# Transformer layer with rotary causal attention and scaled gated feed-forward

A Trainium2 kernel in raw Bass, and a series of changes to it. Each change is traced through the code, then its result is given.

The kernel normalises eight 128-row tiles of `x`, projects them to q, k and v, applies a rotary embedding, runs causal attention in two passes (row maxima, then exponentials), projects and adds the residual, and ends with a tanh-based gated feed-forward. Before any instruction is emitted, `plan_steps` simulates all steps and fixes each engine's order and the PSUM banks that the tensor steps take. Each engine then walks its own list in `order[...]`, and the order between engines comes only from counting semaphores such as `qk_done`, `qk_biased` and `scale_in`. Most work buffers have two slots indexed by `n % 2`, guarded by waits on the step two earlier. Tensor steps also wait, through `former` and `emptied`, until the previous reader of their bank has finished.

## The inputs

The reference program's inputs, by name, type and shape:

~~~text
L0_attn_x: float32 [1, 1024, 256]
L0_attn_Wq: float32 [256, 256]
L0_attn_bq: float32 [256]
L0_attn_Wk: float32 [256, 256]
L0_attn_bk: float32 [256]
L0_attn_Wv: float32 [256, 256]
L0_attn_bv: float32 [256]
L0_attn_Wo: float32 [256, 256]
L0_attn_bo: float32 [256]
L0_ffn_gate_w: float32 [256, 768]
L0_ffn_up_w: float32 [256, 768]
L0_ffn_down_w: float32 [768, 256]
L0_ffn_gate_scale: float32 [768]
L0_ffn_up_scale: float32 [768]
L0_ffn_down_scale: float32 [256]
~~~

## The kernel

This version passes the check below. Parts that the changes do not touch are left out, as marked.

~~~python
import numpy as np
import concourse.bass as bass
from concourse import mybir
from concourse.alu_op_type import AluOpType as ALU
from contextlib import ExitStack
P = 128
PATIENCE = {}
FAVOUR = {}
STACKS_BY_DVE = [4 * t for t in range(8)]
COS_BY_DVE = []
SPREAD_BY_DVE = []
MAX_AHEAD = 3
ROUND_AT = 60000.0
SECOND_PASS = list(range(8))
class Plan:
    HOP, HOP_TO_PE = 200.0, 290.0
    HOP_SAME = 80.0
    def __init__(self, patience, favour):
        self.steps, self.last = {}, {}
        self.patience, self.favour = patience, favour
    def add(self, step, engine, ns, after=(), banks=0, keeps=False, frees=None, late=0.0):
        kind = step[0]
        after = [a for a in after if a is not None]
        if kind in self.last:
            after.append(self.last[kind])
        self.steps[step] = (engine, ns, after, banks, frees, late)
        self.last[kind] = step
    @staticmethod
    def choose(bank_free, banks, t):
        if banks == 2:
            pairs = [(max(t, bank_free[b][0], bank_free[b + 1][0]), b) for b in range(0, 8, 2)
                     if b in bank_free and b + 1 in bank_free]
            return [min(pairs)[1], min(pairs)[1] + 1] if pairs else None
        singles = [(max(t, bank_free[b][0]), b ^ 1 in bank_free, b) for b in bank_free]
        return [min(singles)[2]] if singles else None
    def solve(self):
        steps = self.steps
        behind, users = {}, {k: [] for k in steps}
# ... lines 39 to 57 left out
        while ready:
# ... lines 59 to 86 left out
            end[k] = t + ns + late
            if frees is not None:
                for b in held.pop(frees):
                    bank_free[b] = (end[k] + self.HOP, k)
            for u in users[k]:
                todo[u] -= 1
                if not todo[u]:
                    ready.add(u)
        return order, banks_of, former, max(end.values())
def plan_steps(T, TC, NG, G, FK, C, units, pieces, exps, first_piece, first_exp, first_pv, weight_pieces):
    p = Plan(PATIENCE, FAVOUR)
    NC = T // TC
    def at(kind, n):
        return (kind, n) if n >= 0 else None
    def by_stack(n):
        return ("stack_dve" if n in STACKS_BY_DVE else "stack_act", n)
    all_stacks = [by_stack(n) for n in range(4 * T)]
    for t in range(T):
        p.add(("x_in", t), f"dma_x{t}", 2700.0 + 1500.0 * min(t, 4))
    for i in range(4):
        p.add(("w_in", i), f"dma_w{i}", 4300.0 + 1500.0 * i)
    for i in range(3):
        p.add(("turn_w", i), "tensor", 700.0, [("w_in", i)], banks=1)
        p.add(("w_copy", i), "scalar", 478.0, [("turn_w", i)], frees=("turn_w", i))
    p.add(("turn_w", 3), "tensor", 430.0, [("w_in", 3)], banks=1)
    p.add(("w_copy", 3), "scalar", 478.0, [("turn_w", 3), ("w_copy", 2)], frees=("turn_w", 3))
    for t in range(T):
        p.add(("stats", t), "vector", 335.0, [("x_in", t), at("mean", t - 2)])
        p.add(("mean", t), "vector", 80.0, [("stats", t), at("xn", t - 2)])
        p.add(("eps", t), "vector", 65.0, [("mean", t)])
        p.add(("power", t), "gpsimd", 464.0, [("eps", t)])
        p.add(("xn", t), "vector", 323.0, [("power", t), at("turn_xn", t - 2)])
        p.add(("bo", t), "gpsimd", 687.0, [("xn", t), at("bo", t - 1)])
        p.add(("turn_xn", t), "tensor", 220.0, [("xn", t)], banks=1)
        p.add(("xn_copy", t), "scalar", 264.0, [("turn_xn", t), at("v", t - 4)], frees=("turn_xn", t))
        p.add(("qk", t), "tensor", 1710.0, [("xn_copy", t), ("w_copy", 1)], banks=1)
        p.add(("bias", t), "vector", 600.0, [("qk", t), at("rope", t - 2)], frees=("qk", t))
        p.add(("v", t), "tensor", 860.0, [("qk", t), ("w_copy", 2)], banks=1)
        p.add(("bias_v", t), "vector", 335.0, [("v", t)], frees=("v", t))
        cos_dve = t in COS_BY_DVE
        if cos_dve:
            p.add(("rope_cos", t), "vector", 600.0, [("bias", t), at("rope_sum", t - 2)])
        p.add(("rope", t), "gpsimd", 1700.0 if cos_dve else 2830.0, [("bias", t), at("rope_sum", t - 2)])
        p.add(("rope_sum", t), "vector", 600.0, [("rope", t), ("rope_cos", t) if cos_dve else None, at("rest", t - 2)])
        spread = t in SPREAD_BY_DVE
# ... lines 132 to 144 left out
    N = len(weight_pieces)
# ... lines 146 to 153 left out
    for u, (c, g) in enumerate(units):
        stacks = [by_stack(n) for n in range(4 * TC * (c + 1))]
        for m, (_, _, _, w, _) in enumerate(pieces[u]):
            n = first_piece[u] + m
            p.add(("max", u, m), "tensor", w / 2.4 + 3.0,
                  [*stacks, flat(pieces, first_piece, n - 1, "max"),
                   flat(pieces, first_piece, n - MAX_AHEAD, "taken")], banks=1)
            p.add(("taken", u, m), "vector", w / 0.96 + 70.0, [("max", u, m), at("neg", u - 2)], frees=("max", u, m))
        p.add(("neg", u), "vector", 520.0, [("taken", u, len(pieces[u]) - 1), at("shift", u - 2)])
        p.add(("shift", u), "tensor", 150.0, [("neg", u)], banks=1)
        p.add(("shift_copy", u), "scalar", 478.0, [("shift", u), at("shift_in", u - 2)], frees=("shift", u))
        p.add(("shift_in", u), "sync", 200.0, [("shift_copy", u)], late=2300.0)
    for v, u in enumerate(SECOND_PASS):
        c, g = units[u]
        for m, (j, pair, q0) in enumerate(exps[v]):
            e, n = first_exp[v] + m, first_pv[v] + j
            p.add(("score", v, m), "tensor", 2 * (C - q0) / 2.4 + 6.0,
                  [("shift_in", u), flat(exps, first_exp, e - 1, "score"),
                   flat(exps, first_exp, e - 2, "exp")], banks=2)
            p.add(("exp", v, m), "scalar", 2 * (C - q0) / 1.2 + 51.0,
                  [("score", v, m), flat([e[::2] for e in exps], first_pv, n - 2, "pv")], frees=("score", v, m))
            if pair == 1:
                if j >= TC * c:
                    p.add(("mask", v, j), "gpsimd", 600.0, [("exp", v, m)])
                p.add(("pv", v, j), "tensor", 940.0 * (C - q0) / C,
                      [("exp", v, m), ("mask", v, j) if j >= TC * c else None,
                       ("bias_v", TC * (c + 1) - 1), ("o_copy", v - 1) if v and j == 0 else None],
                      banks=1 if j == 0 else 0)
        p.add(("o_copy", v), "scalar", 478.0, [("pv", v, exps[v][-1][0]), at("turn_o", v - 2)], frees=("pv", v, 0))
        p.add(("turn_o", v), "tensor", 440.0, [("o_copy", v), ("turn_w", 3)], banks=1)
        p.add(("norm", v), "vector", 630.0, [("turn_o", v), at("norm", v - 1)], frees=("turn_o", v))
    for t in range(T):
        c = t // TC
        p.add(("turn_attn", t), "tensor", 220.0, [("norm", chunk_done(units, c) - 1), *all_stacks], banks=1)
        p.add(("attn_copy", t), "scalar", 264.0, [("turn_attn", t), at("project", t - 2)], frees=("turn_attn", t))
        p.add(("project", t), "tensor", 880.0, [("attn_copy", t), ("w_copy", 3)], banks=1)
        p.add(("resid", t), "vector", 335.0, [("project", t), ("bo", T - 1)], frees=("project", t))
        p.add(("stats2", t), "vector", 335.0, [("resid", t), at("mean2", t - 2)])
        p.add(("mean2", t), "vector", 80.0, [("stats2", t), at("xn2", t - 2)])
# ... lines 193 to 217 left out
    return p.solve()
def chunk_done(units, c):
    return max(v for v, u in enumerate(SECOND_PASS) if units[u][0] == c) + 1
def flat(lists, first, n, kind):
    if n < 0:
        return None
    u = max(i for i in range(len(lists)) if first[i] <= n)
    if kind == "pv":
        return (kind, u, n - first[u])
    return (kind, u, n - first[u])
def build(nc, x, Wq, bq, Wk, bk, Wv, bv, Wo, bo, gate_w, up_w, down_w, gate_scale, up_scale,
          down_scale, cos_t, sin_t, causal, ident, out):
    fp32, bf16, fp32r, i32 = mybir.dt.float32, mybir.dt.bfloat16, mybir.dt.float32r, mybir.dt.int32
    ACT = mybir.ActivationFunctionType
    AX = mybir.AxisListType
    S, E = x.shape[1], x.shape[2]
    H, D = 16, 16
    F = gate_w.shape[1]
    T = S // P
    EK = E // P
    FK = F // P
    C = 512
    NC = S // C
    TC = C // P
    G = 4
    NG = H // G
    SCALE = 1.0 / float(np.sqrt(D))
    STACK = 6 * D
    ROWS = STACK + 2
    X_LOADS = [(0, 1), (1, 2), (2, 4), (4, T)]
# ... lines 248 to 267 left out
    WP = 384
# ... lines 269 to 275 left out
    with ctx:
        def sb(name, shape, dt=fp32, scope=ctx):
            return scope.enter_context(nc.sbuf_tensor(name, shape, dt))
        def sem(name):
            return ctx.enter_context(nc.semaphore(name))
# ... lines 281 to 284 left out
        probs = sb("probs", [P, 2, G, C])
        wo_t = sb("wo_t", [P, EK, E])
        w_gate = sb("w_gate", [P, EK, F], fp32r)
        w_up = sb("w_up", [P, EK, F], fp32r)
        w_down = sb("w_down", [P, FK, E], fp32r)
        causal_sb = sb("causal_sb", [P, C])
        ident_sb = sb("ident_sb", [P, P])
        ident_bf = sb("ident_bf", [P, P], bf16)
        ones_row = sb("ones_row", [2, S], bf16)
        bo_bc = sb("bo_bc", [P, E])
        down_bc = sb("down_bc", [P, E])
        gate_col = sb("gate_col", [P, FK])
        up_col = sb("up_col", [P, FK])
        half_gate = sb("half_gate", [P, FK])
        half_gu = sb("half_gu", [P, FK])
# ... lines 300 to 306 left out
        max_junk = sb("max_junk", [P, 4, C], bf16)
        stats = sb("stats", [P, 2, 6])
        mean_var = sb("mean_var", [P, 2, 2])
        var_eps = sb("var_eps", [P, 2, 1])
        rstd = sb("rstd", [P, 2, 1])
        stats2 = sb("stats2", [P, 2, 6])
        mean_var2 = sb("mean_var2", [P, 2, 2])
        var_eps2 = sb("var_eps2", [P, 2, 1])
        rstd2 = sb("rstd2", [P, 2, 1])
        minus_half = sb("minus_half", [P, 1])
        inv_sum = sb("inv_sum", [P, 2, TC, G])
        loaded = ExitStack()
        w_in = sb("w_in", [P, 4, EK, E], scope=loaded)
        loaded.close()
        attn_s = sb("attn_s", [P, T, E])
        o_sb = sb("o_sb", [P, 2, C])
        early = ExitStack()
        def sa(name, shape, dt=fp32):
            return sb(name, shape, dt, early)
        w_t = sa("w_t", [P, EK, 3 * E])
        bias_bc = sa("bias_bc", [P, 3 * E])
        cos_sb = sa("cos_sb", [P, T, D])
        sin_sb = sa("sin_sb", [P, T, D])
        xn = sa("xn", [P, 2, E])
        xn_t = sa("xn_t", [P, 4, EK, P])
        qk = sa("qk", [P, 2, 2 * E])
        qk_cos = sa("qk_cos", [P, 2, 2 * E])
        qk_sin = sa("qk_sin", [P, 2, 2 * E])
        qk_rot = sa("qk_rot", [P, 2, 2 * E])
        rest = sa("rest", [P, 2, 2 * E])
        parts = sa("parts", [P, 2, 2 * H, 6, D], bf16)
        early.close()
        attn_t = sb("attn_t", [P, 2, EK, P])
        xn2 = sb("xn2", [P, 2, E])
        xh = sb("xh", [P, EK, C], fp32r)
        xl = sb("xl", [P, EK, C], fp32r)
        tanh_sb = sb("tanh_sb", [P, 2, C])
        gated = sb("gated", [P, 2, C])
        fuse = sb("fuse", [P, 2, C])
# ... lines 346 to 349 left out
        ps = ctx.enter_context(nc.psum_tensor("ps", [P, 8, C], fp32))
        x_in = [sem(f"x_in{n}") for n in range(len(X_LOADS))]
        qkv_w_in = [sem(f"qkv_w_in{i}") for i in range(3)]
        wo_in, bias_in, rope_in = sem("wo_in"), sem("bias_in"), sem("rope_in")
        ident_in, mask_in, scale_in, bo_in, ones_in = (sem("ident_in"), sem("mask_in"), sem("scale_in"),
                                                       sem("bo_in"), sem("ones_in"))
        raw_in = [sem(f"raw_in{i}") for i in range(2)]
        shift_in = [sem(f"shift_in{u}") for u in range(len(units))]
        stored = [sem(f"stored{k}") for k in range(2 * NC)]
        half_set, ones_set, v_pads_set, ident_ready = (sem("half_set"), sem("ones_set"), sem("v_pads_set"),
                                                       sem("ident_ready"))
        w_turned, w_copied = sem("w_turned"), sem("w_copied")
        stats_ready, mean_ready, stats2_ready, mean2_ready = (sem("stats_ready"), sem("mean_ready"),
                                                              sem("stats2_ready"), sem("mean2_ready"))
        var_ready, rstd_ready, xn_ready, bo_added = sem("var_ready"), sem("rstd_ready"), sem("xn_ready"), sem("bo_added")
        xn_turned, xn_copied, qk_done, v_done = sem("xn_turned"), sem("xn_copied"), sem("qk_done"), sem("v_done")
# ... lines 366 to 388 left out
        piece_width = [min(WP, w_dst[m].shape[2] - c0) for m, _, c0 in weight_pieces]
        def heads(buf, n, side):
            return buf[:, n % 2, side * E:(side + 1) * E].rearrange("p (h d) -> p h d", d=D)
        def blocks(n, side, which):
            return parts[:, n % 2, side * H:(side + 1) * H, which[side], :]
        def spread(src, dst):
            return src if dst.shape[2] == 1 else src.to_broadcast(dst.shape)
        def one(buf, n, side):
            return heads(buf, n, side).unsqueeze(2)
        def stack_copy(n):
            t, b = divmod(n, 4)
            return ((q_stack, k_stack)[b // 2][0:STACK, 8 * (b % 2):8 * (b % 2) + 8, t * P:(t + 1) * P],
                    ps[0:STACK, banks_of["turn_stack", n][0], :].bitcast(bf16).rearrange("p (h s) -> p h s", h=8))
        def dve_stacks(tiles):
            return len([n for n in STACKS_BY_DVE if n < 4 * tiles])
        @block.sync
        def _(sp):
            for n, (t0, t1) in enumerate(X_LOADS):
                sp.dma_start(x_sb[:, t0:t1, :], x[0, t0 * P:t1 * P, :].rearrange("(t p) e -> p t e", p=P)
                             ).then_inc(x_in[n], 16)
                if n < 3:
                    sp.dma_start(w_in[:, n, :, :], (Wq, Wk, Wv)[n].rearrange("(b p) e -> p b e", p=P)
                                 ).then_inc(qkv_w_in[n], 16)
            sp.dma_start(w_in[:, 3, :, :], Wo.rearrange("(b p) e -> p b e", p=P)).then_inc(wo_in, 16)
            sp.dma_start(causal_sb[:, :], causal).then_inc(mask_in, 16)
            sp.wait_ge(ones_set, 1)
            sp.dma_start(k_stack[STACK:ROWS, :, :],
                         ones_row[:, :].unsqueeze(1).to_broadcast([2, H, S])).then_inc(ones_in, 16)
            for step in order["sync"]:
                kind, n = step
                if kind == "raw":
                    m, kt, c0 = weight_pieces[n]
                    if n >= 2:
                        sp.wait_ge(piece_rounded, n - 1)
                    sp.dma_start(w_raw[:, n % 2, 0:piece_width[n]],
                                 (gate_w, up_w, down_w)[m][kt * P:(kt + 1) * P, c0:c0 + piece_width[n]]
                                 ).then_inc(raw_in[n % 2], 16)
                elif kind == "shift_in":
                    c, g = units[n]
                    sp.wait_ge(shift_copied, n + 1)
                    for p in range(2):
                        sp.dma_start(q_stack[STACK + p:STACK + p + 1, g * G:(g + 1) * G, c * C:(c + 1) * C],
                                     max_rows[p * G:(p + 1) * G, n % 2, :]).then_inc(shift_in[n], 16)
                elif kind == "store":
                    t = 2 * n
                    sp.wait_ge(out_ready, n + 1)
                    sp.dma_start(out[0, t * P:(t + 2) * P, :].rearrange("(t p) e -> p t e", p=P),
                                 out_sb[:, n % 2, :, :]).then_inc(stored[n], 16)
            for s in stored:
                sp.wait_ge(s, 16)
        @block.gpsimd
        def _(pool):
            nc.gpsimd.memset(minus_half[:, :], -0.5).then_inc(half_set, 1)
            pool.wait_ge(half_set, 1)
            nc.gpsimd.memset(ones_row[:, :], 1.0).then_inc(ones_set, 1)
            pool.wait_ge(ones_set, 1)
            for step in order["gpsimd"]:
                kind, n = step[:2]
                if kind == "power":
                    pool.wait_ge(var_ready, n + 1)
                    nc.gpsimd.tensor_tensor(rstd[:, n % 2, :], var_eps[:, n % 2, :], minus_half[:, :],
                                            ALU.pow).then_inc(rstd_ready, 1)
                elif kind == "bo":
                    if n == 0:
                        pool.wait_ge(bo_in, 16)
                    pool.wait_ge(xn_ready, n + 1)
                    nc.gpsimd.tensor_tensor(x_sb[:, n, :], x_sb[:, n, :], bo_bc[:, :], ALU.add).then_inc(bo_added, 1)
                elif kind == "rope":
                    if n == 0:
                        pool.wait_ge(rope_in, 32)
                    pool.wait_ge(qk_biased, n + 1)
                    if n >= 2:
# ... lines 461 to 478 left out
                elif kind == "round":
                    raw, e = w_raw[:, n % 2, 0:piece_width[n]], w_exp[:, n % 2, 0:piece_width[n]]
                    pool.wait_ge(magic_ready, n + 1)
                    nc.gpsimd.tensor_tensor(raw, raw, e, ALU.add).then_inc(piece_cut, 1)
                    pool.wait_ge(piece_cut, 2 * n + 1)
                    nc.gpsimd.tensor_tensor(raw, raw, e, ALU.subtract).then_inc(piece_cut, 1)
                elif kind == "rounded":
                    m, kt, c0 = weight_pieces[n]
# ... lines 487 to 507 left out
                elif kind == "out":
                    pool.wait_ge(scaled_done, n + 1)
                    if n >= 2:
                        pool.wait_ge(stored[n - 2], 16)
                    nc.gpsimd.tensor_tensor(out_sb[:, n % 2, :, :], scaled[:, n % 2, :, :],
                                            x_sb[:, 2 * n:2 * n + 2, :], ALU.add).then_inc(out_ready, 1)
        @block.scalar
        def _(act):
            act.dma_start(ident_sb[:, :], ident).then_inc(ident_in, 16)
            for i, b in enumerate((bq, bk, bv)):
                act.dma_start(bias_bc[:, i * E:(i + 1) * E],
                              b.rearrange("(a n) -> a n", a=1).to_broadcast([P, E])).then_inc(bias_in, 16)
            act.dma_start(cos_sb[:, :, :], cos_t.rearrange("(t p) d -> p t d", p=P)).then_inc(rope_in, 16)
            act.dma_start(sin_sb[:, :, :], sin_t.rearrange("(t p) d -> p t d", p=P)).then_inc(rope_in, 16)
            act.dma_start(bo_bc[:, :], bo.rearrange("(a n) -> a n", a=1).to_broadcast([P, E])).then_inc(bo_in, 16)
            act.dma_start(down_bc[:, :], down_scale.rearrange("(a n) -> a n", a=1).to_broadcast([P, E])).then_inc(scale_in, 16)
            act.dma_start(gate_col[:, :], gate_scale.rearrange("(a p) -> p a", p=P),
                          allow_slow_non_contiguous=True).then_inc(scale_in, 16)
            act.dma_start(up_col[:, :], up_scale.rearrange("(a p) -> p a", p=P),
                          allow_slow_non_contiguous=True).then_inc(scale_in, 16)
            act.wait_ge(ident_in, 16)
            nc.scalar.copy(ident_bf[:, :], ident_sb[:, :]).then_inc(ident_ready, 1)
            for step in order["scalar"]:
                kind, n = step[:2]
                if kind == "w_copy":
                    act.wait_ge(w_turned, n + 1)
                    dst = w_t[:, :, n * E:(n + 1) * E] if n < 3 else wo_t[:, :, :]
                    nc.scalar.copy(dst, ps[:, banks_of["turn_w", n][0], :].rearrange("p (k f) -> p k f", k=EK)
                                   ).then_inc(w_copied, 1)
                elif kind == "xn_copy":
# ... lines 538 to 560 left out
                elif kind == "exp":
# ... lines 562 to 564 left out
                    b0, b1 = banks_of["score", v, m]
                    act.wait_ge(scored, first_exp[v] + m + 1)
                    if k >= 2:
                        act.wait_ge(pv_done, k - 1)
                    nc.scalar.activation(probs[:, k % 2, 2 * pair:2 * pair + 2, q0:C],
                                         ps[:, b0:b1 + 1:b1 - b0, q0:C], ACT.Exp, scale=SCALE).then_inc(exp_done, 1)
                elif kind == "shift_copy":
                    act.wait_ge(shift_turned, n + 1)
                    if n >= 2:
                        act.wait_ge(shift_in[n - 2], 32)
                    nc.scalar.copy(max_rows[:, n % 2, :],
                                   ps[0:2 * G, banks_of["shift", n][0], 0:C // 2].bitcast(bf16)).then_inc(shift_copied, 1)
                elif kind == "o_copy":
                    act.wait_ge(pv_done, first_pv[n + 1])
                    if n >= 2:
                        act.wait_ge(o_turned, n - 1)
                    nc.scalar.copy(o_sb[:, n % 2, :], ps[:, banks_of["pv", n, 0][0], :]).then_inc(o_copied, 1)
                elif kind == "attn_copy":
                    act.wait_ge(attn_turned, n + 1)
# ... lines 584 to 603 left out
                elif kind == "fh":
                    act.wait_ge(fuse_done, n + 1)
                    if n >= 2:
                        act.wait_ge(down_done, n - 1)
                    nc.scalar.copy(fh[:, n % 2, :], fuse[:, n % 2, :]).then_inc(fh_ready, 1)
        @block.vector
        def _(dve):
            n_steps = [0]
            def then_wait(ins):
                n_steps[0] += 1
                ins.then_inc(dve_step, 1)
                dve.wait_ge(dve_step, n_steps[0])
            nc.vector.memset(v_ones[:, :, :, D + 1:32], 0.0)
            nc.vector.memset(v_ones[:, :, :, D:D + 1], 1.0).then_inc(v_pads_set, 1)
            for step in order["vector"]:
                kind, n = step[:2]
                if kind == "stats":
                    dve.wait_ge(x_in[[t1 > n for _, t1 in X_LOADS].index(True)], 16)
                    if n >= 2:
                        dve.wait_ge(mean_ready, n - 1)
                    nc.vector.bn_stats(stats[:, n % 2, :], x_sb[:, n, :]).then_inc(stats_ready, 1)
                elif kind == "mean":
                    dve.wait_ge(stats_ready, n + 1)
                    if n >= 2:
                        dve.wait_ge(xn_ready, n - 1)
                    nc.vector.bn_aggr(mean_var[:, n % 2, :], stats[:, n % 2, :]).then_inc(mean_ready, 1)
                elif kind == "eps":
                    dve.wait_ge(mean_ready, n + 1)
                    nc.vector.tensor_scalar(var_eps[:, n % 2, :], mean_var[:, n % 2, 1:2], 1e-5, None, ALU.add).then_inc(var_ready, 1)
                elif kind == "xn":
                    dve.wait_ge(rstd_ready, n + 1)
# ... lines 635 to 638 left out
                elif kind == "bias":
                    if n == 0:
                        dve.wait_ge(bias_in, 48)
                    dve.wait_ge(qk_done, n + 1)
                    if n >= 2:
# ... lines 644 to 646 left out
                elif kind == "bias_v":
                    dve.wait_ge(v_done, n + 1)
                    nc.vector.tensor_tensor(v_ones[:, n, :, 0:D],
                                            ps[:, banks_of["v", n][0], 0:E].rearrange("p (h d) -> p h d", d=D),
                                            bias_bc[:, 2 * E:3 * E].rearrange("p (h d) -> p h d", d=D), ALU.add).then_inc(v_biased, 1)
                elif kind == "rope_cos":
                    dve.wait_ge(qk_biased, n + 1)
# ... lines 654 to 684 left out
                elif kind == "exponent":
# ... lines 686 to 689 left out
                    nc.vector.tensor_scalar(w_exp[:, n % 2, 0:w].bitcast(i32), w_raw[:, n % 2, 0:w].bitcast(i32),
                                            0x7F800000, None, ALU.bitwise_and).then_inc(exponent_ready, 1)
                elif kind == "magic":
                    w = piece_width[n]
# ... lines 694 to 724 left out
                elif kind == "neg":
# ... lines 726 to 733 left out
                    top = top.rearrange("p (t h) -> p t h", h=G)
                    then_wait(nc.vector.tensor_scalar(neg_max[:, i, :, 0, :], top, -1.0, None, ALU.mult))
                    nc.vector.scalar_tensor_tensor(neg_max[:, i, :, 1, :], top, -1.0, neg_max[:, i, :, 0, :],
                                                   ALU.mult, ALU.subtract).then_inc(neg_ready, 1)
# ... lines 738 to 761 left out
                elif kind == "eps2":
                    dve.wait_ge(mean2_ready, n + 1)
                    nc.vector.tensor_scalar(var_eps2[:, n % 2, :], mean_var2[:, n % 2, 1:2], 1e-5, None, ALU.add).then_inc(var2_ready, 1)
                elif kind == "xn2":
                    dve.wait_ge(rstd2_ready, n + 1)
# ... lines 767 to 770 left out
                elif kind == "xl":
                    c, i = divmod(n, TC)
                    dve.wait_ge(xh_ready, n + 1)
                    nc.vector.tensor_tensor(xl[:, :, i * P:(i + 1) * P],
                                            ps[:, banks_of["turn_xn2", n][0], 0:EK * P].rearrange("p (k s) -> p k s", k=EK),
                                            xh[:, :, i * P:(i + 1) * P].bitcast(fp32), ALU.subtract).then_inc(xl_ready, 1)
                elif kind == "gated":
                    dve.wait_ge(tanh_done, n + 1)
                    if n >= 2:
                        dve.wait_ge(fuse_done, n - 1)
                    nc.vector.scalar_tensor_tensor(gated[:, n % 2, :], tanh_sb[:, n % 2, :], 1.0,
                                                   ps[:, banks_of["gate", n][0], :], ALU.add, ALU.mult).then_inc(gated_done, 1)
                elif kind == "fuse":
                    it = n % FK
                    if n == 0:
                        then_wait(nc.vector.tensor_tensor(half_gu[:, :], half_gate[:, :], up_col[:, :], ALU.mult))
                    dve.wait_ge(up_done, n + 1)
                    dve.wait_ge(gated_done, n + 1)
                    if n >= 2:
                        dve.wait_ge(fl_ready, n - 1)
                    nc.vector.scalar_tensor_tensor(fuse[:, n % 2, :], gated[:, n % 2, :], half_gu[:, it:it + 1],
                                                   ps[:, banks_of["up", n][0], :], ALU.mult, ALU.mult).then_inc(fuse_done, 1)
                elif kind == "scaled":
                    c, b = divmod(n, 2)
                    dve.wait_ge(down_done, FK * (c + 1))
                    if n >= 2:
                        dve.wait_ge(out_ready, n - 1)
                    nc.vector.tensor_tensor(scaled[:, b, :, :],
                                            ps[:, banks_of["down", FK * c][b], :].rearrange("p (t e) -> p t e", t=2),
                                            down_bc[:, :].unsqueeze(1).to_broadcast([P, 2, E]), ALU.mult).then_inc(scaled_done, 1)
                if step == ("bias", 0):
                    dve.wait_ge(scale_in, 48)
                    then_wait(nc.vector.tensor_scalar(half_gate[:, :], gate_col[:, :], 0.5, None, ALU.mult))
        @block.tensor
        def _(pe):
            empties = {"w_copy": w_copied, "xn_copy": xn_copied, "bias": qk_biased,
                       "bias_v": v_biased, "shift_copy": shift_copied, "o_copy": o_copied, "norm": normed,
                       "attn_copy": attn_copied, "resid": resid_done, "xl": xl_ready, "gated": gated_done,
                       "fuse": fuse_done,
                       "scaled": scaled_done}
            def emptied(step):
                if step[0] == "taken":
                    return max_taken, first_piece[step[1]] + step[2] + 1
                if step[0] == "exp":
                    return exp_done, first_exp[step[1]] + step[2] + 1
                if step[0] == "stack_dve":
                    return stack_dve, len([n for n in STACKS_BY_DVE if n <= step[1]])
                if step[0] == "stack_act":
                    return stack_act, step[1] + 1 - len([n for n in STACKS_BY_DVE if n <= step[1]])
                return empties[step[0]], step[1] + 1
            for step in order["tensor"]:
                kind, n = step[:2]
                bank = banks_of.get(step, [None])
                for last_user in former.get(step, []):
                    if last_user:
                        pe.wait_ge(*emptied(last_user))
                if kind == "turn_w":
                    if n == 0:
                        pe.wait_ge(ident_in, 16)
                    pe.wait_ge(qkv_w_in[n] if n < 3 else wo_in, 16)
                    for k in range(EK):
                        for b in range(EK):
                            o = (k * EK + b) * P
# ... lines 834 to 870 left out
                elif kind == "max":
# ... lines 872 to 879 left out
                    nc.tensor.matmul(ps[:, bank[0], 0:w], q_stack[0:STACK, g * G + h, t * P:(t + 1) * P],
                                     k_stack[0:STACK, g * G + h, k0:k0 + w], start=True, stop=True).then_inc(max_scored, 1)
                elif kind == "shift":
                    pe.wait_ge(neg_ready, n + 1)
# ... lines 884 to 887 left out
                elif kind == "score":
# ... lines 889 to 891 left out
                    if m == 0:
                        if v == 0:
                            pe.wait_ge(ones_in, 16)
                        pe.wait_ge(shift_in[SECOND_PASS[v]], 32)
                    for i in range(2):
                        h = g * G + 2 * pair + i
# ... lines 898 to 922 left out
                elif kind == "turn_attn":
                    if n == 0:
                        if dve_stacks(T):
                            pe.wait_ge(stack_dve, dve_stacks(T))
                        pe.wait_ge(stack_act, 4 * T - dve_stacks(T))
                    pe.wait_ge(normed, chunk_done(units, n // TC))
                    for k in range(EK):
                        last = nc.tensor.transpose(ps[:, bank[0], k * P:(k + 1) * P], attn_s[:, n, k * P:(k + 1) * P], ident_sb[:, :])
# ... lines 931 to 944 left out
                elif kind in ("gate", "up"):
# ... lines 946 to 949 left out
                    if kind == "gate" and n == 0:
                        pe.wait_ge(piece_rounded, len(weight_pieces))
                    w, done = (w_gate, gate_done) if kind == "gate" else (w_up, up_done)
                    for k in range(EK):
# ... lines 954 to 969 left out
_INS = ['L0_attn_x', 'L0_attn_Wq', 'L0_attn_bq', 'L0_attn_Wk', 'L0_attn_bk', 'L0_attn_Wv', 'L0_attn_bv',
        'L0_attn_Wo', 'L0_attn_bo', 'L0_ffn_gate_w', 'L0_ffn_up_w', 'L0_ffn_down_w', 'L0_ffn_gate_scale',
        'L0_ffn_up_scale', 'L0_ffn_down_scale']
def _constants():
    S, D, C = 1024, 16, 512
    pos = np.arange(S, dtype=np.float32)[:, None]
    theta = np.repeat(-np.arange(0, D, 2, dtype=np.float32) / np.float32(D), 2)
    angles = pos * np.power(np.float32(10000.0), theta)[None, :]
    sign = np.where(np.arange(D) % 2 == 0, -1.0, 1.0).astype(np.float32)
    causal = np.zeros((P, C), np.float32)
    causal[:, C - P:] = np.where(np.arange(P)[None, :] > np.arange(P)[:, None], -3.0e38, 0.0)
    return {"cos": np.cos(angles), "sin": np.sin(angles) * sign, "causal": causal,
            "ident": np.eye(P, dtype=np.float32)}
def kernel(**inputs):
# ... lines 984 to 987 left out
    for name, a in [(n, inputs[n]) for n in _INS] + list(_constants().items()):
        a = np.ascontiguousarray(a)
        arrays[f"in_{name}_dram"] = a
        args.append(nc.dram_tensor(f"in_{name}_dram", a.shape, mybir.dt.from_np(a.dtype), kind="ExternalInput").ap())
    out = nc.dram_tensor("out_0_dram", (1, 1024, 256), mybir.dt.float32, kind="ExternalOutput").ap()
# ... lines 993 to 996 left out
~~~

## The check

Each version is built for the chip and then run in the instruction-level simulator with its race detector on. The run must end, and the outputs must be finite and agree with the reference within bounds. A version can fail by a data race (a PSUM bank conflict among them), a semaphore race, a deadlock, NaN or inf, wrong values, a read of memory that it has not written, or a refusal by the build. The simulator fills memory that was never written with NaN and refuses most reads of bytes that still belong to an earlier tile.

## Change 1, to the kernel above

~~~diff
--- before.py
+++ after.py
@@ -9,6 +9,7 @@
 STACKS_BY_DVE = [4 * t for t in range(8)]
 COS_BY_DVE = []
 SPREAD_BY_DVE = []
+WARM_UP = 8
 MAX_AHEAD = 3
 ROUND_AT = 60000.0
 SECOND_PASS = list(range(8))
@@ -290,6 +291,8 @@
         causal_sb = sb("causal_sb", [P, C])
         ident_sb = sb("ident_sb", [P, P])
         ident_bf = sb("ident_bf", [P, P], bf16)
+        warm = sb("warm", [P, C], bf16)
+        exp_of_zero = sb("exp_of_zero", [1, 1])
         ones_row = sb("ones_row", [2, S], bf16)
         bo_bc = sb("bo_bc", [P, E])
         down_bc = sb("down_bc", [P, E])
@@ -356,6 +359,7 @@
         raw_in = [sem(f"raw_in{i}") for i in range(2)]
         shift_in = [sem(f"shift_in{u}") for u in range(len(units))]
         stored = [sem(f"stored{k}") for k in range(2 * NC)]
+        warm_set = sem("warm_set")
         half_set, ones_set, v_pads_set, ident_ready = (sem("half_set"), sem("ones_set"), sem("v_pads_set"),
                                                        sem("ident_ready"))
         w_turned, w_copied = sem("w_turned"), sem("w_copied")
@@ -403,14 +407,35 @@
             return len([n for n in STACKS_BY_DVE if n < 4 * tiles])
         @block.sync
         def _(sp):
-            for n, (t0, t1) in enumerate(X_LOADS):
+            def load_x(n):
+                t0, t1 = X_LOADS[n]
                 sp.dma_start(x_sb[:, t0:t1, :], x[0, t0 * P:t1 * P, :].rearrange("(t p) e -> p t e", p=P)
                              ).then_inc(x_in[n], 16)
-                if n < 3:
-                    sp.dma_start(w_in[:, n, :, :], (Wq, Wk, Wv)[n].rearrange("(b p) e -> p b e", p=P)
-                                 ).then_inc(qkv_w_in[n], 16)
-            sp.dma_start(w_in[:, 3, :, :], Wo.rearrange("(b p) e -> p b e", p=P)).then_inc(wo_in, 16)
+            def load_w(n):
+                sp.dma_start(w_in[:, n, :, :], (Wq, Wk, Wv, Wo)[n].rearrange("(b p) e -> p b e", p=P)
+                             ).then_inc(qkv_w_in[n] if n < 3 else wo_in, 16)
+            def load_bias(n):
+                sp.dma_start(bias_bc[:, n * E:(n + 1) * E],
+                             (bq, bk, bv)[n].rearrange("(a n) -> a n", a=1).to_broadcast([P, E])).then_inc(bias_in, 16)
+            load_x(0)
+            load_w(0)
+            load_x(1)
+            load_bias(0)
+            load_bias(1)
+            load_w(2)
+            load_bias(2)
+            sp.dma_start(cos_sb[:, :, :], cos_t.rearrange("(t p) d -> p t d", p=P)).then_inc(rope_in, 16)
+            sp.dma_start(sin_sb[:, :, :], sin_t.rearrange("(t p) d -> p t d", p=P)).then_inc(rope_in, 16)
+            load_x(2)
+            load_x(3)
+            sp.dma_start(bo_bc[:, :], bo.rearrange("(a n) -> a n", a=1).to_broadcast([P, E])).then_inc(bo_in, 16)
+            load_w(3)
             sp.dma_start(causal_sb[:, :], causal).then_inc(mask_in, 16)
+            sp.dma_start(down_bc[:, :], down_scale.rearrange("(a n) -> a n", a=1).to_broadcast([P, E])).then_inc(scale_in, 16)
+            sp.dma_start(gate_col[:, :], gate_scale.rearrange("(a p) -> p a", p=P),
+                         allow_slow_non_contiguous=True).then_inc(scale_in, 16)
+            sp.dma_start(up_col[:, :], up_scale.rearrange("(a p) -> p a", p=P),
+                         allow_slow_non_contiguous=True).then_inc(scale_in, 16)
             sp.wait_ge(ones_set, 1)
             sp.dma_start(k_stack[STACK:ROWS, :, :],
                          ones_row[:, :].unsqueeze(1).to_broadcast([2, H, S])).then_inc(ones_in, 16)
@@ -438,6 +463,7 @@
                 sp.wait_ge(s, 16)
         @block.gpsimd
         def _(pool):
+            nc.gpsimd.memset(warm[:, :], 0.0).then_inc(warm_set, 1)
             nc.gpsimd.memset(minus_half[:, :], -0.5).then_inc(half_set, 1)
             pool.wait_ge(half_set, 1)
             nc.gpsimd.memset(ones_row[:, :], 1.0).then_inc(ones_set, 1)
@@ -514,17 +540,9 @@
         @block.scalar
         def _(act):
             act.dma_start(ident_sb[:, :], ident).then_inc(ident_in, 16)
-            for i, b in enumerate((bq, bk, bv)):
-                act.dma_start(bias_bc[:, i * E:(i + 1) * E],
-                              b.rearrange("(a n) -> a n", a=1).to_broadcast([P, E])).then_inc(bias_in, 16)
-            act.dma_start(cos_sb[:, :, :], cos_t.rearrange("(t p) d -> p t d", p=P)).then_inc(rope_in, 16)
-            act.dma_start(sin_sb[:, :, :], sin_t.rearrange("(t p) d -> p t d", p=P)).then_inc(rope_in, 16)
-            act.dma_start(bo_bc[:, :], bo.rearrange("(a n) -> a n", a=1).to_broadcast([P, E])).then_inc(bo_in, 16)
-            act.dma_start(down_bc[:, :], down_scale.rearrange("(a n) -> a n", a=1).to_broadcast([P, E])).then_inc(scale_in, 16)
-            act.dma_start(gate_col[:, :], gate_scale.rearrange("(a p) -> p a", p=P),
-                          allow_slow_non_contiguous=True).then_inc(scale_in, 16)
-            act.dma_start(up_col[:, :], up_scale.rearrange("(a p) -> p a", p=P),
-                          allow_slow_non_contiguous=True).then_inc(scale_in, 16)
+            act.dma_start(w_in[:, 1, :, :], Wk.rearrange("(b p) e -> p b e", p=P)).then_inc(qkv_w_in[1], 16)
+            act.wait_ge(warm_set, 1)
+            nc.scalar.activation(exp_of_zero[:, :], warm[0:1, 0:1], ACT.Exp)
             act.wait_ge(ident_in, 16)
             nc.scalar.copy(ident_bf[:, :], ident_sb[:, :]).then_inc(ident_ready, 1)
             for step in order["scalar"]:
@@ -798,7 +816,7 @@
                     nc.vector.tensor_tensor(scaled[:, b, :, :],
                                             ps[:, banks_of["down", FK * c][b], :].rearrange("p (t e) -> p t e", t=2),
                                             down_bc[:, :].unsqueeze(1).to_broadcast([P, 2, E]), ALU.mult).then_inc(scaled_done, 1)
-                if step == ("bias", 0):
+                if step == ("bias", T - 1):
                     dve.wait_ge(scale_in, 48)
                     then_wait(nc.vector.tensor_scalar(half_gate[:, :], gate_col[:, :], 0.5, None, ALU.mult))
         @block.tensor
@@ -818,6 +836,9 @@
                 if step[0] == "stack_act":
                     return stack_act, step[1] + 1 - len([n for n in STACKS_BY_DVE if n <= step[1]])
                 return empties[step[0]], step[1] + 1
+            pe.wait_ge(warm_set, 1)
+            for _ in range(WARM_UP):
+                nc.tensor.matmul(ps[:, 7, :], warm[:, 0:P], warm[:, :], start=True, stop=True)
             for step in order["tensor"]:
                 kind, n = step[:2]
                 bank = banks_of.get(step, [None])
~~~

The change moves most constant loads from the scalar queue to a reordered sync queue, adds a zeroed `warm` tile for an early Exp and eight matmuls into PSUM bank 7, and moves the `half_gate` computation to step `("bias", T - 1)`. Two things are to be checked: whether every reader of `half_gate` runs after its later write, and whether bank 7's first planned user is ordered after the warm-up matmuls.

`half_gate` is written on the vector queue inside `then_wait`, so every vector step placed after `("bias", 7)` is issued once that write is complete. Its wait needs `scale_in` at 48; the sync queue issues three loads of 16 each, with no wait in front of them. The other moved loads still bring `bias_in` to 48, `rope_in` to 32 and `bo_in` to 16, and `Wk` is loaded once, from the scalar queue. In the plan `rope` 7 follows `bias` 7, and `rope_sum` 7, a vector step, follows `rope` 7. Stacks 28 to 31 hold tile 7's q and k columns, and `turn_attn` 0 waits for `stack_dve` at 8 and `stack_act` at 24, all 32 copies. `project`, `resid` and the feed-forward, with `half_gu` in `fuse` 0, come later, so they see the new write.

The memset of `warm` is the pool's first instruction and raises `warm_set` to the 1 awaited. The printed plan gives banks to tensor steps only, and the TensorE page of the Trainium skill says matmuls start and complete in program order. Bank 7's first planned user therefore writes after all eight warm-up matmuls. They leave 0 × 0 = 0.0, which a `start=True` matmul overwrites and which would add nothing to a sum.

Verdict: it passes the check.

Result: the version passed the check.

## Change 2, on top of change 1

~~~diff
--- before.py
+++ after.py
@@ -836,9 +836,6 @@
                 if step[0] == "stack_act":
                     return stack_act, step[1] + 1 - len([n for n in STACKS_BY_DVE if n <= step[1]])
                 return empties[step[0]], step[1] + 1
-            pe.wait_ge(warm_set, 1)
-            for _ in range(WARM_UP):
-                nc.tensor.matmul(ps[:, 7, :], warm[:, 0:P], warm[:, :], start=True, stop=True)
             for step in order["tensor"]:
                 kind, n = step[:2]
                 bank = banks_of.get(step, [None])
~~~

The change removes the tensor engine's wait on `warm_set` and its `WARM_UP` matmuls into PSUM bank 7, leaving the `warm` memset and the early Exp in place. Two things are to be checked: whether every later read of `ps` bank 7 covers only bytes written by planned steps, and whether the scalar engine's Exp remains ordered after the memset of `warm` by `warm_set`.

The removed matmul was the only printed line that named bank 7 by number. The printed readers take their bank from `banks_of` of the tensor step whose output they read, and `plan_steps` never had a warm-up step, so the bank choice does not change. `turn_w` fills four 128-column blocks at `o` = 0, 128, 256 and 384, exactly the 512 columns that `w_copy` reads. `turn_attn` fills two such blocks, 256 columns. The tensor stream is again that of the kernel at the top, which runs on PSUM prefilled with NaN with no warm-up at all. No reader depended on the zeros left in bank 7.

The pool's first instruction, `nc.gpsimd.memset(warm[:, :], 0.0).then_inc(warm_set, 1)`, has no wait before it. The scalar queue waits with `act.wait_ge(warm_set, 1)`: one increment against a wait for 1, raised when the memset completes. The Exp then reads one written element, computes exp(0) = 1 and puts it in `exp_of_zero`, a buffer of its own. The memset and this read are now the only uses of `warm`, and they are ordered.

Verdict: it passes the check.

Result: the version passed the check.

## Change 3, on top of change 1

~~~diff
--- before.py
+++ after.py
@@ -292,7 +292,6 @@
         ident_sb = sb("ident_sb", [P, P])
         ident_bf = sb("ident_bf", [P, P], bf16)
         warm = sb("warm", [P, C], bf16)
-        exp_of_zero = sb("exp_of_zero", [1, 1])
         ones_row = sb("ones_row", [2, S], bf16)
         bo_bc = sb("bo_bc", [P, E])
         down_bc = sb("down_bc", [P, E])
@@ -542,7 +541,7 @@
             act.dma_start(ident_sb[:, :], ident).then_inc(ident_in, 16)
             act.dma_start(w_in[:, 1, :, :], Wk.rearrange("(b p) e -> p b e", p=P)).then_inc(qkv_w_in[1], 16)
             act.wait_ge(warm_set, 1)
-            nc.scalar.activation(exp_of_zero[:, :], warm[0:1, 0:1], ACT.Exp)
+            nc.scalar.activation(warm[0:1, 0:1], warm[0:1, 1:2], ACT.Exp)
             act.wait_ge(ident_in, 16)
             nc.scalar.copy(ident_bf[:, :], ident_sb[:, :]).then_inc(ident_ready, 1)
             for step in order["scalar"]:
~~~

The change drops the `exp_of_zero` buffer and makes the early Exp read `warm[0:1, 1:2]` and write `warm[0:1, 0:1]`. Two things are to be checked: whether the Exp's write to `warm` is ordered against the warm-up matmuls' reads of `warm`, and whether what those matmuls leave in `ps` bank 7 is overwritten before any step reads that bank.

Three engines touch `warm`. The pool's memset writes it and raises `warm_set` to 1. The tensor engine waits for that 1 and issues eight matmuls, each reading `warm[:, 0:P]` and `warm[:, :]`; both operands include element [0, 0]. The scalar engine waits for the same 1 and then writes `warm[0:1, 0:1]`. Both waits open on the same increment. The warm-up matmuls carry no `then_inc`, and between `act.wait_ge(warm_set, 1)` and the Exp there is no wait on a tensor semaphore. The Exp can thus write [0, 0] while any of the eight matmuls is still reading it: a write after read that nothing orders.

In bank 7 the racing value reaches only `ps[0, 7, 0]`, as 0 or exp(0) = 1, because every other product has a zero factor. Planned tensor steps follow on the same queue, and a `start=True` matmul overwrites the element. A chip would lose only warm-up products that no step asks for, but the race detector requires the write to `warm` to be ordered after the matmuls' reads, and it is not.

Verdict: it fails with a data race.

Result: the version failed with a data race.

~~~text
RaceCondition: Single-core race (core 0)
WRITE(warm) without proper synchronization with prior op READ(warm) which is PE instruction #8, but this WRITE is only synchronized with PE instructions through #0.
Prior Instruction I-2099 :  PE Matmult out=[dt.float32@ps_set+3584:[[4096, 128], [1, 512]]] in=[dt.bfloat16@warm_set:[[512, 128], [1, 512]], dt.bfloat16@warm_set:[[512, 128], [1, 128]]] start_tensor_calc=True stop_tensor_calc=True tile_size=(128, 128) tile_position=(0, 0) 
Current Instruction I-439 : ACT Activation wait:S[warm_set]>=1 out=[dt.bfloat16@warm_set:[[512, 1], [1, 1]]] in=[dt.bfloat16@warm_set+1:[[512, 1], [1, 1]], 0, 1, 0] func=ActivationFunctionType.Exp 
~~~
